# A change to a kernel

A Trainium2 kernel in raw Bass. Each change is traced through the code before it is run; then its result is given, and at the end why.

## The kernel

This version passes the check below. Parts that the changes do not touch are left out, as marked.

~~~python
from contextlib import ExitStack
import concourse.bass as bass
from concourse import mybir
P = 128
F32 = mybir.dt.float32
F32R = mybir.dt.float32r
I32 = mybir.dt.int32
ALU = mybir.AluOpType
ACT = mybir.ActivationFunctionType
AX_X = mybir.AxisListType.X
B, S, D = 64, 64, 512
H = 4 * D
R, KD = 3, 256
TOK = 512
NT = B * S // TOK
BT = TOK // S
DC = D // P
JH = H // P
NP = TOK // P
SCALE = float(D) ** -0.5
# ... lines 21 to 23 left out
QT, QA, QC, QM = DC, DC, JH, 2 * JH
# ... lines 25 to 28 left out
LATE = B - BT
NG = 2 * R
NPAIR = B // 2 + 2 * ((R - 1) // 2)
NSLOT = 2 * NPAIR
UNROLL = 4
LOOPS = (NPAIR - 3) // UNROLL
CB1, MB1, BP, CB2, MB2 = 0, JH, 2 * JH, 2 * JH + DC, 2 * JH + 2 * DC
NBIAS = 2 * JH + 3 * DC
def program(nc, xT, xk, w1c, w1m, w2c, w2m, wqT, wkT, wvT, wp, bias, target, role,
            wd, wu, bd, bu, gamma, beta, out):
    wa_dram = nc.dram_tensor("wa_blocks", (2 * DC, P, D), F32).ap()
    z_dram = nc.dram_tensor("z_by_batch", (B, P, DC * S), F32).ap()
    ctx = ExitStack()
    with ctx:
        def sb(name, shape, dt=F32, on=ctx):
# ... lines 44 to 49 stand in the diff
        ident = sb("ident", [P, P])
        ident_r = sb("ident_r", [P, P], F32R)
        iota_p = sb("iota_p", [P, DC])
        iota_f = sb("iota_f", [P, NSLOT])
        ohb = sb("ohb", [P, DC, B])
        first_t = sb("first_t", [1, NPAIR], I32)
        second_t = sb("second_t", [1, NPAIR], I32)
        role_t = sb("role_t", [1, NPAIR], I32)
        brow = sb("brow", [2, R, KD + D], F32R)
        mhalf = sb("mhalf", [P, 1])
        ones2f = sb("ones2f", [2, P])
# ... lines 61 to 74 stand in the diff
        h_hi, h_lo = hl("h", [P, 2, TOK], main)
        w2_hi, w2_lo = hl("w2", [P, W2_RING, D], main)
        w2_st = sb("w2_st", [P, W2_RING, D], on=main)
        w1_st = sb("w1_st", [P, W1_STAGE, D], on=main)
        w1_hi, w1_lo = hl("w1", [P, W1_RING, D], main)
        a_hi, a_lo = hl("a", [P, DC, TOK], main)
        c_hi, c_lo = hl("c", [P, DC, TOK], main)
        xr = sb("xr", [P, DC, TOK], on=main)
        zb = sb("zb", [P, BT, DC, S], on=main)
        hf = sb("hf", [P, 2, TOK], on=main)
        mx = sb("mx", [P, 1], on=main)
        nmx = sb("nmx", [P, 1], on=main)
        rs = sb("rs", [P, 1], on=main)
# ... lines 88 to 114 stand in the diff
        wu_hi, wu_lo = hl("wu", [P, R, KD // P, D])
        with ExitStack() as staging:
            l1_st = sb("l1_st", [P, R, DC * KD], on=staging)
        z_hi, z_lo = hl("z", [P, 4, DC, P])
        zs = sb("zs", [P, 4, 2, DC, S])
# ... lines 120 to 134 left out
        def bank(name):
            return ctx.enter_context(nc.psum_tensor(name, [P, 512], F32))
        hb = [bank("hb0"), bank("hb1")]
# ... lines 138 to 145 stand in the diff
        w1_loaded = [sem(f"w1_loaded{k}") for k in range(W1_STAGE)]
        w2_loaded = [sem(f"w2_loaded{k}") for k in range(W2_RING)]
        w1_hi_s, w1_lo_s = sem("w1_hi_split"), sem("w1_lo_split")
        w2_hi_s, w2_lo_s = sem("w2_hi_split"), sem("w2_lo_split")
# ... lines 150 to 162 stand in the diff
        const_in, const_s, pool_c = sem("constants_loaded"), sem("dve_constants"), sem("pool_constants")
        ohb_s, zero_p = sem("onehot_bias"), sem("p_exp_zeroed")
        qk_loaded = [sem(f"wq_wk_loaded{k}") for k in range(DC)]
        wv_loaded, wp_loaded = sem("wv_loaded"), sem("wp_loaded")
        qw_hi, qw_lo = sem("projection_hi"), sem("projection_lo")
        wa_mm, wa_out, wa_stored = sem("product_mm"), sem("product_out"), sem("product_stored")
        sort_in, sort_v, sort_mm, sorted_s = sem("roles_loaded"), sem("sort_vector"), sem("sort_mm"), sem("order_ready")
        l1_loaded, l1_hi, l1_lo = [sem("down_loaded"), sem("up_loaded")], sem("adapter_hi"), sem("adapter_lo")
        rows_loaded = sem("bias_rows_loaded")
        row_hi, row_lo, row_in = sem("bias_row_hi"), sem("bias_row_lo"), sem("bias_row_moved")
        gb_loaded, ones_s, mhalf_s = sem("gamma_beta_loaded"), sem("ones_ready"), sem("minus_half")
        zl = [sem(f"z_loaded{k}") for k in range(4)]
        zh_s, zl_s = sem("z_hi_split"), sem("z_lo_split")
        d_mm, gelu_s, ht_mm, ht_hi_s, ht_lo_s = sem("down_mm"), sem("gelu_done"), sem("ht_mm"), sem("ht_hi_ready"), sem("ht_lo_ready")
        u_mm, st_s, mv_s, ve_s = sem("up_mm"), sem("stats"), sem("mean_var"), sem("var_eps")
        rstd_s, nb_s, yn_s, yg_s, yo_s = sem("rstd"), sem("neg_mean_rstd"), sem("normalised"), sem("times_gamma"), sem("row_ready")
# ... lines 179 to 204 stand in the diff
            sp.wait_ge(wa_stored, 32)
            def load_w1(q, k, src, reuse=True):
# ... lines 207 to 284 left out
            for m in range(sp_loops * UNROLL, NPAIR):
                unit(m, m % 4, m + 6 < NPAIR)
            for s in range(2):
                uses = (NPAIR + 1 - s) // 2
                sp.wait_ge(b_stored[s], 16 * uses)
# ... lines 290 to 295 stand in the diff
            pool.wait_ge(pool_c, 2)
            pool.wait_ge(mhalf_s, 1)
            nc.gpsimd.affine_select(out=ident[:], in_=ident[:], compare_op=ALU.not_equal, fill=1.0,
                                    base=0, pattern=[[-1, P]], channel_multiplier=1).then_inc(pool_c, 1)
            nc.gpsimd.affine_select(out=before[:], in_=before[:], compare_op=ALU.is_gt, fill=0.0,
                                    base=0, pattern=[[1, B]], channel_multiplier=-1).then_inc(pool_c, 1)
            nc.gpsimd.iota(iota_p[:], pattern=[[P, DC]], base=0, channel_multiplier=1,
                           allow_small_or_imprecise_dtypes=True).then_inc(pool_c, 1)
            nc.gpsimd.iota(iota_f[:], pattern=[[1, NSLOT]], base=0, channel_multiplier=0,
                           allow_small_or_imprecise_dtypes=True).then_inc(pool_c, 1)
            nc.gpsimd.iota(even[:], pattern=[[2, B // 2]], base=0, channel_multiplier=0,
                           allow_small_or_imprecise_dtypes=True).then_inc(pool_c, 1)
# ... lines 308 to 322 stand in the diff
                    pool.wait_ge(xk_lo_s, i * NP + (NP + p - 1))
                    load_xk(i + 1, p)
                pool.wait_ge(x_lo_s, i * DC + 2 * DC)
                nxt = (i + 2) % NT
                pool.dma_start(x_st[:], xT[bass.ds(nxt, 1)].rearrange("o p c n -> (o p) c n")).then_inc(x_loaded, 16)
# ... lines 328 to 331 left out
                pool.dma_start(xr[:], xT[bass.ds(i + 1, 1)].rearrange("o p c n -> (o p) c n")).then_inc(xr_loaded, 16)
            pool.wait_ge(x_lo_s, (NT + 1) * DC)
            pool.dma_start(l1_st[:], wd.rearrange("p r k n -> p r (k n)")).then_inc(l1_loaded[0], 16)
            pool.wait_ge(l1_lo, R)
# ... lines 336 to 348 left out
            def store_first(n, slot):
# ... lines 350 to 352 left out
                pool.dma_start(dst, yo[0:S, slot, :]).then_inc(a_stored[slot], 16)
# ... lines 354 to 363 left out
            store_first(NPAIR - 1, (NPAIR - 1) % 2)
            for s in range(2):
                pool.wait_ge(a_stored[s], 16 * ((NPAIR + 1 - s) // 2))
        @block.scalar
# ... lines 368 to 377 stand in the diff
                else:
                    act.wait_ge(w1_loaded[k % W1_STAGE], (q - 2 * DC - k % W1_STAGE) * (16 // W1_STAGE) + 16)
                nc.scalar.copy(w1_hi[:, k % W1_RING, :], w1_st[:, k % W1_STAGE, :]).then_inc(w1_hi_s, 1)
            def split_w2(n, k):
                act.wait_ge(w2_loaded[k % W2_RING], (n - k % W2_RING) * (16 // W2_RING) + 16)
# ... lines 383 to 416 stand in the diff
                    nc.scalar.activation(a_hi[:, c, :], hb[c % 2][:], ACT.Identity,
                                         bias=bcol(BP + c)).then_inc(h_hi_s, 1)
                    split_w1(q + c + W1_AHEAD, pos + c + W1_AHEAD)
            def gelu(g, j, col):
# ... lines 421 to 423 left out
                nc.scalar.activation(hf[:, j % 2, :], hb[j % 2][:], ACT.Gelu,
                                     bias=bcol(col + j)).then_inc(h_hi_s, 1)
            def stage_c(g, q, pos, n, x_next):
                for j in range(JH):
                    split_w1(q + j + W1_AHEAD, pos + j + W1_AHEAD)
                    gelu(g, j, CB1)
                    split_w2(n + j + 1, j + 1)
                    if 4 <= j < 4 + DC:
                        split_x(x_next, j - 4)
# ... lines 433 to 446 left out
            def split_l1(j):
                for load, w, j0 in ((0, wd_hi, 4), (1, wu_hi, 10)):
                    if j0 <= j < j0 + R:
                        act.wait_ge(l1_loaded[load], 16)
                        nc.scalar.copy(w[:, j - j0].rearrange("p k n -> p (k n)"), l1_st[:, j - j0, :]).then_inc(l1_hi, 1)
            def split_z(n, slot):
                if isinstance(n, int) and n < 2:
                    act.wait_ge(l1_lo, 2 * R)
                act.wait_ge(zl[slot], (n - slot) * 8 + 32)
                nc.scalar.copy(z_hi[:, slot].rearrange("p c (k s) -> p c k s", k=2),
                               zs[:, slot].rearrange("p k c s -> p c k s")).then_inc(zh_s, 1)
            def cms_hi(t):
                for c in range(DC):
                    act.wait_ge(cf_s, t * DC + c + 1)
# ... lines 461 to 480 stand in the diff
                split_w1(QT + QA + j + W1_AHEAD, j + W1_AHEAD)
                gelu(2 * DC, j, CB1)
                if j == 0:
                    act.wait_ge(w2_loaded[1], 16)
                    nc.scalar.copy(w2_hi[:, 1, :], w2_st[:, 1, :]).then_inc(w2_hi_s, 1)
# ... lines 486 to 506 left out
            def gelu_pair(n, slot):
                act.wait_ge(d_mm, n + 1)
                nc.scalar.activation(hs[:, slot, :], d_ps[slot][:, 0:KD], ACT.Gelu).then_inc(gelu_s, 1)
            def normalise(n, slot):
                act.wait_ge(nb_s, n + 1)
                nc.scalar.activation(yn[:, slot, :], u_ps[slot][:], ACT.Identity, bias=nbias[:, slot:slot + 1],
                                     scale=rstd[:, slot:slot + 1]).then_inc(yn_s, 1)
# ... lines 514 to 522 stand in the diff
                        act.wait_ge(u_mm, n)
                    split_z(n + 3, (u + 3) % 4)
            gelu_pair(0, 0)
# ... lines 526 to 535 left out
        def _(dve):
            nc.vector.memset(pe_[:], 0.0).then_inc(zero_p, 1)
            nc.vector.memset(ones[:], 1.0).then_inc(const_s, 1)
            dve.wait_ge(pool_c, 7)
            nc.vector.tensor_copy(ident_r[:], ident[:]).then_inc(const_s, 1)
# ... lines 541 to 557 stand in the diff
                    dve.wait_ge(w1_lo_s, DC)
# ... lines 559 to 587 stand in the diff
                    link(nc.vector.tensor_scalar(flags[:], even[:], y_bank[0:B, NG + r:NG + r + 1], None, ALU.is_lt))
                    link(nc.vector.reduce_sum(half[:, r:r + 1], flags[:], AX_X))
                link(nc.vector.memset(start[:, 0:1], 0.0))
                for r in range(1, NG):
                    link(nc.vector.scalar_tensor_tensor(out=start[:, r:r + 1], in0=half[:, r - 1:r], scalar=2.0,
# ... lines 593 to 597 left out
            def sort_pairs():
# ... lines 599 to 606 left out
                nc.vector.tensor_copy(first_t[:], pick[:, 0]).then_inc(sorted_s, 1)
                nc.vector.tensor_copy(role_t[:], pick[:, 1]).then_inc(sorted_s, 1)
                nc.vector.tensor_copy(second_t[:], pick[:, 2]).then_inc(sorted_s, 1)
            def split_w1(q, k):
                dve.wait_ge(w1_hi_s, q + 1)
                nc.vector.tensor_tensor(w1_lo[:, k % W1_RING, :], w1_st[:, k % W1_STAGE, :],
                                        f32(w1_hi[:, k % W1_RING, :]), ALU.subtract).then_inc(w1_lo_s, 1)
            def split_w2(n, k):
                dve.wait_ge(w2_hi_s, n + 1)
                nc.vector.tensor_tensor(w2_lo[:, k % W2_RING, :], w2_st[:, k % W2_RING, :],
                                        f32(w2_hi[:, k % W2_RING, :]), ALU.subtract).then_inc(w2_lo_s, 1)
            def split_x(t, c):
# ... lines 619 to 631 stand in the diff
                nc.vector.reciprocal(rinv[:], rs[:]).then_inc(rinv_s, 1)
                dve.wait_ge(rinv_s, m + 1)
                nc.vector.tensor_scalar(pn[:], pe_[:], rinv[:], None, ALU.mult).then_inc(pn_s, 1)
            def split_xk(m, p):
# ... lines 636 to 659 stand in the diff
                                        ALU.subtract).then_inc(h_lo_s, 1)
            def stage_a(g, q, pos, between=None):
                for c in range(DC):
                    dve.wait_ge(h_hi_s, g + c + 1)
                    nc.vector.scalar_tensor_tensor(out=a_lo[:, c, :], in0=hb[c % 2][:], scalar=bcol(BP + c),
                                                   in1=f32(a_hi[:, c, :]), op0=ALU.add,
                                                   op1=ALU.subtract).then_inc(h_lo_s, 1)
# ... lines 667 to 675 left out
            def stage_c(g, q, pos, n, x_next, more={}):
                for j in range(JH):
                    split_w1(q + j + W1_AHEAD, pos + j + W1_AHEAD)
                    h_lo_half(g, j)
                    split_w2(n + j + 1, j + 1)
                    if 4 <= j < 4 + DC:
                        split_x(x_next, j - 4)
                    if j in more:
                        more[j]()
# ... lines 685 to 723 left out
            def add_x(t, c):
                dve.wait_ge(cf_s, t * DC + c + 1)
                dve.wait_ge(xr_loaded, t * 16 + 16)
                nc.vector.tensor_tensor(xr[:, c, :], xr[:, c, :], cf[:, c, :], ALU.add).then_inc(xr_sum, 1)
            def cms_lo(t, c):
                dve.wait_ge(c_hi_s, t * DC + c + 1)
                nc.vector.tensor_tensor(c_lo[:, c, :], cf[:, c, :], f32(c_hi[:, c, :]),
                                        ALU.subtract).then_inc(c_lo_s, 1)
            def z_chunk(t, c, n_end):
# ... lines 733 to 735 left out
                nc.vector.scalar_tensor_tensor(out=zt[:, c % 2, :], in0=acc[c][:], scalar=bcol(MB2 + c),
                                               in1=xr[:, c, :], op0=ALU.add, op1=ALU.add).then_inc(zt_s, 1)
                dve.wait_ge(zt_s, t * DC + c + 1)
                nc.vector.tensor_scalar(zb[:, :, c, :], batches(zt[:, c % 2, :]), 0.0, 1.0,
# ... lines 740 to 759 stand in the diff
                q = i * Q_ITER + Q_PRE
                n = i * (2 * JH) + JH
                t_lo_half(g, 0)
                split_w1(q + W1_AHEAD, W1_AHEAD)
# ... lines 764 to 847 left out
        def _(pe):
            def mm3(ps, w, x, first, last):
                nc.tensor.matmul(ps, w[0], x[0], start=first, stop=False)
                nc.tensor.matmul(ps, w[0], x[1], start=False, stop=False)
                return nc.tensor.matmul(ps, w[1], x[0], start=False, stop=last)
            def chunk(pair, k, cols):
                return [half[:, k, cols] for half in pair]
            ALL = slice(0, TOK)
            def w1_block(k, c):
                cols = slice(c * P, (c + 1) * P)
# ... lines 858 to 870 stand in the diff
                nc.tensor.matmul(y_bank[0:B, 0:NG], before[:], onehot[:], start=True, stop=True).then_inc(sort_mm, 1)
                nc.tensor.matmul(y_bank[0:B, NG:2 * NG], ones[:], onehot[:], start=True, stop=True).then_inc(sort_mm, 1)
            def sort_gather():
                pe.wait_ge(sort_v, 8 + 2 * NG + 1 + (NG - 1) + 4)
                for v in range(3):
                    ins = nc.tensor.matmul(y_bank[0:1, 64 + v * NSLOT:64 + (v + 1) * NSLOT], batch_f[:, v:v + 1],
                                           slot1[:], start=True, stop=True)
                ins.then_inc(sort_mm, 1)
            def project(g, c, w, x, first=None):
# ... lines 880 to 883 left out
                for k in range(DC):
                    ins = mm3(hb[c % 2][:], w1_block(w + c, k), chunk(x, k, ALL), k == 0, k == DC - 1)
                ins.then_inc(h_mm, 1)
            def half_step(pos, bank, kq, x, first, last, ready=None):
                for k in range(DC):
                    if ready is not None and k in (0, DC - 1):
                        pe.wait_ge(h_lo_s, ready - (k == 0))
                    ins = mm3(hb[bank][:], w1_block(pos + kq, k), chunk(x, k, ALL), first and k == 0, last and k == DC - 1)
                if last:
                    ins.then_inc(h_mm, 1)
            def second_layer(g_next, j, free=None):
                pe.wait_ge(h_lo_s, g_next)
                if free is not None:
                    pe.wait_ge(*free)
                for c in range(DC):
                    cols = slice(c * P, (c + 1) * P)
# ... lines 900 to 926 stand in the diff
                    if j:
                        second_layer(g + j, j - 1, free if j == 1 else None)
                    if j in more:
                        more[j]()
            def stage_m(g, pos, t, pair, flush=None):
# ... lines 932 to 935 left out
                pe.wait_ge(h_lo_s, g)
                half_step(pos, 1, 2, (a_hi, a_lo), True, False)
# ... lines 938 to 965 stand in the diff
            with pe.Fori(0, NT - 1) as i:
                g = i * G_ITER + G_PRE
                pe.wait_ge(x_lo_s, i * DC + 2 * DC)
                project(g, 0, 0, (x_hi, x_lo))
                second_layer(g, JH - 1)
                for c in range(1, DC):
# ... lines 972 to 978 stand in the diff
                    project(ga, c, QT + QM, (y_hi, y_lo))
                stage_c(ga + DC, (zt_s, i * DC + DC))
            g = (NT - 1) * G_ITER + G_PRE
            stage_m(g, 0, NT - 1, None, flush=lambda: second_layer(g, JH - 1))
# ... lines 983 to 989 stand in the diff
                return ap[:, bass.ds(r, 1)].rearrange("p o n -> p (o n)")
            def down(n, u):
# ... lines 992 to 995 left out
                for k in range(DC):
                    w = [rows(half[:, :, k, :], r) for half in (wd_hi, wd_lo)]
                    ins = mm3(ps, (z_hi[:, u % 4, k, :], z_lo[:, u % 4, k, :]), w, False, k == DC - 1)
                ins.then_inc(d_mm, 1)
            def turn(n, u, reuse):
                r = pair_role(n)
                pe.wait_ge(gelu_s, n + 1)
                for k in range(KD // P):
                    ins = nc.tensor.transpose(ht_ps[u % 2][:, k * P:(k + 1) * P], hs[:, u % 2, k * P:(k + 1) * P],
# ... lines 1005 to 1017 left out
            def up(n, u, r):
                pe.wait_ge(ht_lo_s, n + 1)
                for k in range(KD // P):
                    w = [rows(half[:, :, k, :], r) for half in (wu_hi, wu_lo)]
                    cols = slice(k * P, (k + 1) * P)
                    ins = mm3(u_ps[u % 2][:], (ht_hi[:, u % 2, cols], ht_lo[:, u % 2, cols]), w, False,
# ... lines 1024 to 1038 left out
def kernel(**inputs):
# ... lines 1040 to 1043 left out
    def rows(w):
# ... lines 1045 to 1077 left out
~~~

## The check

Each version is built for the chip and then run in the instruction-level simulator with its race detector on. The run must end, and the outputs must be finite and agree with the reference within bounds. A version can fail by a data race, a semaphore race, a deadlock, NaN or inf, wrong values, a read of memory that it has not written, or a refusal by the build. The simulator fills memory that was never written with NaN and refuses most reads of bytes that still belong to an earlier tile. The race detector takes semaphore waits and drains, with what follows from them, as order. Queue order serves between TensorE's matmuls and transposes, except in the row-tile case below; on another engine it does not order a compute instruction's write after an earlier compute instruction's read, whatever the distance. It also counts as data races, when nothing orders them, two engines on one PSUM bank and 32-partition quadrant, reads included; two matmuls from different row tiles of one tiling mode into one bank and quadrant; and two Pool instructions in which different Q7 cores both read or both write the same 16 partitions, the cores being counted from each operand's start partition. A wait on an engine's compute instruction covers its earlier compute instructions. Most reads of SBUF or PSUM bytes last written under another tensor's name are refused, padding included.

## Change 1, to the kernel above

~~~diff
--- before.py
+++ after.py
@@ -44,6 +44,8 @@
             return on.enter_context(nc.sbuf_tensor(name, shape, dt))
         def sem(name):
             return ctx.enter_context(nc.semaphore(name))
+        def f32(ap):
+            return ap.bitcast(F32)
         def hl(name, shape, on=ctx):
             return sb(name + "_hi", shape, F32R, on), sb(name + "_lo", shape, F32R, on)
         bias_sb = sb("bias_sb", [P, NBIAS])
@@ -61,14 +63,34 @@
         ones2 = sb("ones2", [2, P], F32R)
         early = ExitStack()
         x_st = sb("x_st", [P, DC, TOK], on=early)
-        x_hi, x_lo = hl("x", [P, DC, TOK], early)
+        x_hl = sb("x_hi_lo", [P, 2, DC, TOK], F32R, early)
+        x_hi, x_lo = x_hl[:, 0], x_hl[:, 1]
         xk_st = sb("xk_st", [P, 2, D], on=early)
         xk_hi, xk_lo = hl("xk", [P, D], early)
         t_hi, t_lo = hl("t", [P, DC, TOK], early)
         y_hi, y_lo = hl("y", [P, DC, TOK], early)
-        with ExitStack() as rows_made:
-            brow_f = sb("brow_f", [1, R, KD + D], on=rows_made)
-            brow_lo = sb("brow_lo", [1, R, KD + D], F32R, rows_made)
+        with ExitStack() as tile0:
+            rows_f = sb("rows_f", [R, KD + D], on=tile0)
+            rows_hi, rows_lo = hl("rows", [R, KD + D], tile0)
+            role_i = sb("role_i", [B, 1], I32, tile0)
+            role_f = sb("role_f", [B, 1], on=tile0)
+            batch_f = sb("batch_f", [B, 3], on=tile0)
+            group_f = sb("group_f", [B, 1], on=tile0)
+            onehot = sb("onehot", [B, NG], on=tile0)
+            before = sb("before", [B, B], on=tile0)
+            ones = sb("ones", [B, B], on=tile0)
+            even = sb("even", [B, B // 2], on=tile0)
+            flags = sb("flags", [B, B // 2], on=tile0)
+            half = sb("half", [B, NG], on=tile0)
+            start = sb("start", [B, NG], on=tile0)
+            rank_r = sb("rank_r", [B, NG], on=tile0)
+            rank = sb("rank", [B, 1], on=tile0)
+            slot1 = sb("slot1", [B, NSLOT], on=tile0)
+            slots = sb("slots", [1, 3, NPAIR, 2], on=tile0)
+            empty = sb("empty", [1, NPAIR, 2], on=tile0)
+            fill = sb("fill", [1, 3, NPAIR], on=tile0)
+            pick = sb("pick", [1, 3, NPAIR], on=tile0)
+            wv_st = sb("wv_st", [P, DC, D], on=tile0)
         main = ExitStack()
         cf = sb("cf", [P, DC, TOK], on=main)
         zt = sb("zt", [P, 2, TOK], on=main)
@@ -88,27 +110,11 @@
         rinv = sb("rinv", [P, 1], on=main)
         pe_ = sb("p_exp", [P, P], on=main)
         pn = sb("p_norm", [P, P], on=main)
-        pt_hi, pt_lo = hl("pt", [P, P], main)
+        s_sb = sb("s_sb", [P, S], on=main)
+        y_sb = sb("y_sb", [P, DC, P], on=main)
+        pt_hl = sb("pt_hi_lo", [P, 2, P], F32R, main)
         tgt_i = sb("tgt_i", [P, B], I32, main)
         tgt_f = sb("tgt_f", [P, B], on=main)
-        role_i = sb("role_i", [B, 1], I32, main)
-        role_f = sb("role_f", [B, 1], on=main)
-        batch_f = sb("batch_f", [B, 3], on=main)
-        group_f = sb("group_f", [B, 1], on=main)
-        onehot = sb("onehot", [B, NG], on=main)
-        before = sb("before", [B, B], on=main)
-        ones = sb("ones", [B, B], on=main)
-        even = sb("even", [B, B // 2], on=main)
-        flags = sb("flags", [B, B // 2], on=main)
-        half = sb("half", [B, NG], on=main)
-        start = sb("start", [B, NG], on=main)
-        rank_r = sb("rank_r", [B, NG], on=main)
-        rank = sb("rank", [B, 1], on=main)
-        slot1 = sb("slot1", [B, NSLOT], on=main)
-        slots = sb("slots", [1, 3, NPAIR, 2], on=main)
-        empty = sb("empty", [1, NPAIR, 2], on=main)
-        fill = sb("fill", [1, 3, NPAIR], on=main)
-        pick = sb("pick", [1, 3, NPAIR], on=main)
         main.close()
         early.close()
         wd_hi, wd_lo = hl("wd", [P, R, DC, KD])
@@ -138,8 +144,16 @@
         acc = [bank(f"acc{c}") for c in range(DC)]
         sp_bank = bank("scores")
         y_bank = bank("yb")
-        s_ps = sp_bank[:, 0:P]
-        pt_ps = sp_bank[:, P:2 * P]
+        def s_parts(bank):
+            return bank[:, 0:2 * P].rearrange("p (h n) -> p h n", h=2)
+        def pt_part(bank):
+            return bank[:, 2 * P:3 * P]
+        def y_parts(bank):
+            return bank[:].rearrange("p (c h n) -> p c h n", c=2, h=2)
+        s_banks = [sp_bank]
+        y_banks = [y_bank, y_bank]
+        s_banks0 = [sp_bank, hb[1]]
+        y_banks0 = [y_bank, hb[0]]
         d_ps = hb
         ht_ps = [sp_bank, y_bank]
         u_ps = acc
@@ -150,13 +164,14 @@
         h_mm = sem("h_mm")
         h_hi_s, h_lo_s = sem("h_hi_ready"), sem("h_lo_ready")
         acc_mm = sem("acc_mm")
+        x0_loaded = sem("x_of_tile0_loaded")
         x_loaded, x_hi_s, x_lo_s = sem("x_loaded"), sem("x_hi_split"), sem("x_lo_split")
         xk_loaded = [sem("xk_loaded0"), sem("xk_loaded1")]
         xk_hi_s, xk_lo_s = sem("xk_hi_split"), sem("xk_lo_split")
-        s_mm, mx_s, nmx_s, exp_s = sem("scores_mm"), sem("row_max"), sem("neg_max"), sem("exp_done")
+        s_mm, s_sum, mx_s, nmx_s, exp_s = sem("scores_mm"), sem("scores_summed"), sem("row_max"), sem("neg_max"), sem("exp_done")
         rinv_s, pn_s = sem("row_inverse"), sem("p_normalised")
         pt_mm, pt_hi_s, pt_lo_s = sem("pt_mm"), sem("pt_hi_ready"), sem("pt_lo_ready")
-        y_mm, y_hi_s, y_lo_s = sem("y_mm"), sem("y_hi_ready"), sem("y_lo_ready")
+        y_mm, y_sum, y_hi_s, y_lo_s = sem("y_mm"), sem("y_summed"), sem("y_hi_ready"), sem("y_lo_ready")
         cf_s, c_hi_s, c_lo_s = sem("cms_f32"), sem("cms_hi_ready"), sem("cms_lo_ready")
         xr_loaded, xr_sum = sem("xr_loaded"), sem("xr_summed")
         zt_s, z_ready, z_stored = sem("z_unclipped"), sem("z_ready"), sem("z_stored")
@@ -179,26 +194,24 @@
         a_stored = [sem("first_stored0"), sem("first_stored1")]
         b_stored = [sem("second_stored0"), sem("second_stored1")]
         zb_rows = zb[:].rearrange("p b c s -> p (b c s)").rearrange("p (k n) -> p k n", k=DC)
-        def f32(ap):
-            return ap.bitcast(F32)
         def bcol(col):
             return bias_sb[:, col:col + 1]
         block = ctx.enter_context(nc.Block())
         @block.sync
         def _(sp):
             for k in range(DC):
-                sp.dma_start(x_st[:, k, :], wqT[:, k, :]).then_inc(qk_loaded[k], 16)
+                sp.dma_start(xr[:, k, :], wqT[:, k, :]).then_inc(qk_loaded[k], 16)
                 sp.dma_start(zb_rows[:, k, :], wkT[:, k, :]).then_inc(qk_loaded[k], 16)
-            sp.dma_start(brow_f[:, :, 0:KD], bd).then_inc(rows_loaded, 16)
-            sp.dma_start(brow_f[:, :, KD:KD + D], bu).then_inc(rows_loaded, 16)
+            sp.dma_start(x_st[:], xT[0]).then_inc(x0_loaded, 16)
+            sp.dma_start(wv_st[:], wvT).then_inc(wv_loaded, 16)
             sp.dma_start(role_i[:], role).then_inc(sort_in, 16)
             sp.dma_start(bias_sb[:], bias).then_inc(const_in, 16)
             sp.dma_start(tgt_i[:], target.to_broadcast([P, B])).then_inc(const_in, 16)
-            sp.dma_start(xr[:], wvT).then_inc(wv_loaded, 16)
             sp.wait_ge(qw_lo, 2 * DC)
             sp.dma_start(zb_rows, wp).then_inc(wp_loaded, 16)
-            sp.wait_ge(row_lo, 1)
-            sp.dma_start(f32(brow[1:2]), f32(brow_lo[:])).then_inc(row_in, 16)
+            for r in range(R):
+                sp.dma_start(f32(brow[0:1, r, :]), f32(rows_hi[r:r + 1, :])).then_inc(row_in, 16)
+                sp.dma_start(f32(brow[1:2, r, :]), f32(rows_lo[r:r + 1, :])).then_inc(row_in, 16)
             for k in range(2):
                 sp.wait_ge(wa_out, DC * (k + 1))
                 sp.dma_start(wa_dram[k * DC:(k + 1) * DC].rearrange("j p n -> p j n"), w1_st[:]).then_inc(wa_stored, 16)
@@ -290,6 +303,8 @@
                 sp.wait_ge(a_stored[s], 16 * uses)
         @block.gpsimd
         def _(pool):
+            pool.dma_start(rows_f[:, 0:KD], bd).then_inc(rows_loaded, 16)
+            pool.dma_start(rows_f[:, KD:KD + D], bu).then_inc(rows_loaded, 16)
             nc.gpsimd.memset(ident[:], 0.0).then_inc(pool_c, 1)
             nc.gpsimd.memset(before[:], 1.0).then_inc(pool_c, 1)
             nc.gpsimd.memset(mhalf[:], -0.5).then_inc(mhalf_s, 1)
@@ -308,15 +323,12 @@
             def load_xk(t, p):
                 pool.dma_start(xk_st[:, p % 2, :], xk[bass.ds(t * NP + p, 1)].rearrange("o p d -> (o p) d")
                                ).then_inc(xk_loaded[p % 2], 16)
-            pool.wait_ge(qw_lo, 2 * DC)
-            pool.dma_start(x_st[:], xT[0]).then_inc(x_loaded, 16)
-            pool.wait_ge(qw_lo, 2 * DC + 1)
-            pool.dma_start(xr[:], xT[0]).then_inc(xr_loaded, 16)
+            pool.wait_ge(x0_loaded, 16)
             for p in range(NP):
                 if p >= 2:
                     pool.wait_ge(xk_lo_s, p - 1)
                 pool.dma_start(xk_st[:, p % 2, :], xk[p]).then_inc(xk_loaded[p % 2], 16)
-            pool.wait_ge(x_lo_s, DC)
+            pool.dma_start(xr[:], xT[0]).then_inc(xr_loaded, 16)
             pool.dma_start(x_st[:], xT[1]).then_inc(x_loaded, 16)
             with pool.Fori(0, NT - 1) as i:
                 for p in range(NP):
@@ -368,10 +380,8 @@
         def _(act):
             for k in range(DC):
                 act.wait_ge(qk_loaded[k], 32)
-                nc.scalar.copy(t_hi[:, k, :], x_st[:, k, :]).then_inc(qw_hi, 1)
+                nc.scalar.copy(t_hi[:, k, :], xr[:, k, :]).then_inc(qw_hi, 1)
                 nc.scalar.copy(y_hi[:, k, :], zb_rows[:, k, :]).then_inc(qw_hi, 1)
-            act.wait_ge(wv_loaded, 16)
-            nc.scalar.copy(a_hi[:], xr[:]).then_inc(qw_hi, 1)
             def split_w1(q, k):
                 if isinstance(q, int) and q < 2 * DC:
                     act.wait_ge(wa_out, DC if q < DC else 2 * DC)
@@ -383,34 +393,37 @@
                 act.wait_ge(acc_mm, n - 1)
                 nc.scalar.copy(w2_hi[:, k % W2_RING, :], w2_st[:, k % W2_RING, :]).then_inc(w2_hi_s, 1)
             def split_x(t, c):
-                act.wait_ge(x_loaded, t * 16 + 16)
+                if isinstance(t, int) and t == 0:
+                    act.wait_ge(x0_loaded, 16)
+                else:
+                    act.wait_ge(x_loaded, t * 16)
                 nc.scalar.copy(x_hi[:, c, :], x_st[:, c, :]).then_inc(x_hi_s, 1)
             def softmax(m):
                 act.wait_ge(nmx_s, m + 1)
                 for k in range(2):
                     r = slice(k * S, (k + 1) * S)
-                    ins = nc.scalar.activation(pe_[r, r], s_ps[r, r], ACT.Exp, bias=nmx[r, :], scale=SCALE,
+                    ins = nc.scalar.activation(pe_[r, r], s_sb[r, :], ACT.Exp, bias=nmx[r, :], scale=SCALE,
                                                accum_out=rs[r, :])
                 ins.then_inc(exp_s, 1)
             def split_xk(m, p):
                 act.wait_ge(xk_loaded[p % 2], (m - p % 2) * 8 + 16)
                 nc.scalar.copy(xk_hi[:], xk_st[:, p % 2, :]).then_inc(xk_hi_s, 1)
-            def split_pt(m):
+            def split_pt(m, bank):
                 act.wait_ge(pt_mm, m + 1)
-                nc.scalar.copy(pt_hi[:], pt_ps).then_inc(pt_hi_s, 1)
-            def split_y(m, p):
-                act.wait_ge(y_mm, m + 1)
-                nc.scalar.copy(y_hi[:, :, p * P:(p + 1) * P],
-                               y_bank[:].rearrange("p (c n) -> p c n", c=DC)).then_inc(y_hi_s, 1)
+                nc.scalar.copy(pt_hl[:, 0], pt_part(bank)).then_inc(pt_hi_s, 1)
+            def split_y(m, p, h):
+                act.wait_ge(y_sum, m * 2 + h + 1)
+                nc.scalar.copy(y_hi[:, 2 * h:2 * h + 2, p * P:(p + 1) * P], y_sb[:, 2 * h:2 * h + 2]).then_inc(y_hi_s, 1)
             def attention(m, s):
                 p = s // 4
                 if s % 4 == 0:
                     softmax(m + p)
                 if s % 4 == 1:
-                    split_pt(m + p)
+                    split_pt(m + p, sp_bank)
                     split_xk(m + p, p)
                 if s % 4 == 2:
-                    split_y(m + p, p)
+                    split_y(m + p, p, 0)
+                    split_y(m + p, p, 1)
             def stage_a(g, q, pos):
                 for c in range(DC):
                     act.wait_ge(h_mm, g + c + 1)
@@ -461,20 +474,31 @@
                     nc.scalar.copy(c_hi[:, c, :], cf[:, c, :]).then_inc(c_hi_s, 1)
             for c in range(DC):
                 split_x(0, c)
-            act.wait_ge(wp_loaded, 16)
-            nc.scalar.copy(c_hi[:], zb_rows).then_inc(qw_hi, 1)
             for k in range(DC):
                 split_w1(k, k)
-            act.wait_ge(zero_p, 1)
+            act.wait_ge(wv_loaded, 16)
             for c in range(DC):
                 act.wait_ge(h_mm, c + 1)
                 nc.scalar.copy(t_hi[:, c, :], hb[c % 2][:]).then_inc(h_hi_s, 1)
-            for s in range(JH):
-                attention(0, s)
-            for k in range(DC):
+                if c == 0:
+                    act.wait_ge(wp_loaded, 16)
+                nc.scalar.copy(a_hi[:, c, :], wv_st[:, c, :]).then_inc(qw_hi, 1)
+                nc.scalar.copy(c_hi[:, c, :], zb_rows[:, c, :]).then_inc(qw_hi, 1)
+            act.wait_ge(zero_p, 1)
+            softmax(0)
+            for p in range(NP):
+                split_pt(p, s_banks0[p % 2])
+                split_xk(p, p)
+                if p + 1 < NP:
+                    softmax(p + 1)
+                else:
+                    for k in range(2):
+                        split_w1(DC + k, DC + k)
+                split_y(p, p, 0)
+                split_y(p, p, 1)
+            for k in range(2, DC):
                 split_w1(DC + k, DC + k)
             stage_a(DC, QT, QT)
-            act.wait_ge(row_in, 16)
             act.wait_ge(w2_loaded[0], 16)
             nc.scalar.copy(w2_hi[:, 0, :], w2_st[:, 0, :]).then_inc(w2_hi_s, 1)
             for j in range(JH):
@@ -514,9 +538,12 @@
             def unit(n, u, z, d, norm):
                 act.wait_ge(ht_mm, n + 1)
                 nc.scalar.copy(ht_hi[:, u % 2, :], ht_ps[u % 2][:, 0:KD]).then_inc(ht_hi_s, 1)
+                early = isinstance(n, int) and n == 1
+                if early:
+                    gelu_pair(n + 1, (u + 1) % 2)
                 if norm:
                     normalise(n - 1, (u - 1) % 2)
-                if d:
+                if d and not early:
                     gelu_pair(n + 1, (u + 1) % 2)
                 if z:
                     if norm:
@@ -541,17 +568,16 @@
             def split_projection(n, lo, hi, src):
                 dve.wait_ge(qw_hi, n + 1)
                 nc.vector.tensor_tensor(lo, src, f32(hi), ALU.subtract).then_inc(qw_lo, 1)
-            for k in range(DC):
-                split_projection(2 * k, t_lo[:, k, :], t_hi[:, k, :], x_st[:, k, :])
-                split_projection(2 * k + 1, y_lo[:, k, :], y_hi[:, k, :], zb_rows[:, k, :])
             nc.vector.memset(ones2f[:], 1.0).then_inc(ones_s, 1)
             dve.wait_ge(ones_s, 1)
             nc.vector.tensor_copy(ones2[:], ones2f[:]).then_inc(ones_s, 1)
             dve.wait_ge(rows_loaded, 32)
-            nc.vector.tensor_copy(brow[0:1], brow_f[:]).then_inc(row_hi, 1)
+            nc.vector.tensor_copy(rows_hi[:], rows_f[:]).then_inc(row_hi, 1)
             dve.wait_ge(row_hi, 1)
-            nc.vector.tensor_tensor(brow_lo[:], brow_f[:], f32(brow[0:1]), ALU.subtract).then_inc(row_lo, 1)
-            split_projection(2 * DC, a_lo[:], a_hi[:], xr[:])
+            nc.vector.tensor_tensor(rows_lo[:], rows_f[:], f32(rows_hi[:]), ALU.subtract).then_inc(row_lo, 1)
+            for k in range(DC):
+                split_projection(2 * k, t_lo[:, k, :], t_hi[:, k, :], xr[:, k, :])
+                split_projection(2 * k + 1, y_lo[:, k, :], y_hi[:, k, :], zb_rows[:, k, :])
             def product(m):
                 dve.wait_ge(wa_mm, m + 1)
                 if m == DC:
@@ -559,29 +585,29 @@
                     dve.wait_ge(wa_stored, 16)
                 k = m % DC
                 nc.vector.tensor_copy(w1_st[:, :, k * P:(k + 1) * P],
-                                      hb[m % 2][:].rearrange("p (j n) -> p j n", j=DC)).then_inc(wa_out, 1)
-            for m in range(DC):
-                product(m)
-            dve.wait_ge(const_in, 32)
-            nc.vector.tensor_copy(tgt_f[:], tgt_i[:]).then_inc(const_s, 1)
-            dve.wait_ge(const_s, 3)
-            for c in range(DC):
-                nc.vector.tensor_scalar(ohb[:, c, :], tgt_f[:], iota_p[:, c:c + 1], bcol(CB2 + c),
-                                        ALU.is_equal, ALU.add).then_inc(ohb_s, 1)
+                                      acc[k][:].rearrange("p (j n) -> p j n", j=DC)).then_inc(wa_out, 1)
+            def onehot_bias():
+                dve.wait_ge(const_in, 32)
+                nc.vector.tensor_copy(tgt_f[:], tgt_i[:]).then_inc(const_s, 1)
+                dve.wait_ge(const_s, 3)
+                for c in range(DC):
+                    nc.vector.tensor_scalar(ohb[:, c, :], tgt_f[:], iota_p[:, c:c + 1], bcol(CB2 + c),
+                                            ALU.is_equal, ALU.add).then_inc(ohb_s, 1)
             did = [0]
             def link(ins):
                 did[0] += 1
                 ins.then_inc(sort_v, 1)
                 dve.wait_ge(sort_v, did[0])
-            dve.wait_ge(sort_in, 16)
-            link(nc.vector.tensor_copy(role_f[:], role_i[:]))
-            link(nc.vector.tensor_scalar(role_f[:], role_f[:], 0.0, float(R - 1), ALU.max, ALU.min))
-            link(nc.vector.tensor_copy(batch_f[:, 0:1], iota_p[0:B, 0:1]))
-            link(nc.vector.memset(batch_f[:, 1:2], 1.0))
-            link(nc.vector.tensor_copy(batch_f[:, 2:3], role_f[:]))
-            link(nc.vector.tensor_scalar(group_f[:], batch_f[:, 0:1], float(LATE), float(R), ALU.is_ge, ALU.mult))
-            link(nc.vector.tensor_tensor(group_f[:], group_f[:], role_f[:], ALU.add))
-            link(nc.vector.tensor_scalar(onehot[:], iota_f[0:B, 0:NG], group_f[:], None, ALU.is_equal))
+            def sort_groups():
+                dve.wait_ge(sort_in, 16)
+                link(nc.vector.tensor_copy(role_f[:], role_i[:]))
+                link(nc.vector.tensor_scalar(role_f[:], role_f[:], 0.0, float(R - 1), ALU.max, ALU.min))
+                link(nc.vector.tensor_copy(batch_f[:, 0:1], iota_p[0:B, 0:1]))
+                link(nc.vector.memset(batch_f[:, 1:2], 1.0))
+                link(nc.vector.tensor_copy(batch_f[:, 2:3], role_f[:]))
+                link(nc.vector.tensor_scalar(group_f[:], batch_f[:, 0:1], float(LATE), float(R), ALU.is_ge, ALU.mult))
+                link(nc.vector.tensor_tensor(group_f[:], group_f[:], role_f[:], ALU.add))
+                link(nc.vector.tensor_scalar(onehot[:], iota_f[0:B, 0:NG], group_f[:], None, ALU.is_equal))
             def sort_slots():
                 dve.wait_ge(sort_mm, 2)
                 for r in range(NG):
@@ -619,13 +645,16 @@
                 dve.wait_ge(x_hi_s, t * DC + c + 1)
                 nc.vector.tensor_tensor(x_lo[:, c, :], x_st[:, c, :], f32(x_hi[:, c, :]),
                                         ALU.subtract).then_inc(x_lo_s, 1)
-            def row_max(m):
+            def row_max(m, bank):
                 dve.wait_ge(s_mm, m + 1)
+                parts = s_parts(bank).rearrange("p h n -> p n h")
                 for k in range(2):
                     r = slice(k * S, (k + 1) * S)
-                    ins = nc.vector.reduce_max(mx[r, :], s_ps[r, r], AX_X)
-                    ins.then_inc(mx_s, 1)
-                dve.wait_ge(mx_s, m * 2 + 2)
+                    ins = nc.vector.reduce_sum(s_sb[r, :], parts[r, r, :], AX_X)
+                ins.then_inc(s_sum, 1)
+                dve.wait_ge(s_sum, m + 1)
+                nc.vector.reduce_max(mx[:], s_sb[:], AX_X).then_inc(mx_s, 1)
+                dve.wait_ge(mx_s, m + 1)
                 nc.vector.tensor_scalar(nmx[:], mx[:], -SCALE, None, ALU.mult).then_inc(nmx_s, 1)
             def normalise_p(m):
                 dve.wait_ge(exp_s, m + 1)
@@ -636,24 +665,26 @@
                 dve.wait_ge(xk_hi_s, m + 1)
                 nc.vector.tensor_tensor(xk_lo[:], xk_st[:, p % 2, :], f32(xk_hi[:]),
                                         ALU.subtract).then_inc(xk_lo_s, 1)
-            def split_pt(m):
+            def split_pt(m, bank):
                 dve.wait_ge(pt_hi_s, m + 1)
-                nc.vector.tensor_tensor(pt_lo[:], pt_ps, f32(pt_hi[:]), ALU.subtract).then_inc(pt_lo_s, 1)
-            def split_y(m, p):
-                dve.wait_ge(y_hi_s, m + 1)
-                cols = slice(p * P, (p + 1) * P)
-                nc.vector.tensor_tensor(y_lo[:, :, cols], y_bank[:].rearrange("p (c n) -> p c n", c=DC),
-                                        f32(y_hi[:, :, cols]), ALU.subtract).then_inc(y_lo_s, 1)
+                nc.vector.tensor_tensor(pt_hl[:, 1], pt_part(bank), f32(pt_hl[:, 0]), ALU.subtract).then_inc(pt_lo_s, 1)
+            def split_y(m, p, h, bank):
+                dve.wait_ge(y_mm, m * 2 + h + 1)
+                nc.vector.reduce_sum(y_sb[:, 2 * h:2 * h + 2], y_parts(bank).rearrange("p c h n -> p c n h"), AX_X).then_inc(y_sum, 1)
+                dve.wait_ge(y_hi_s, m * 2 + h + 1)
+                half = (slice(None), slice(2 * h, 2 * h + 2), slice(p * P, (p + 1) * P))
+                nc.vector.tensor_tensor(y_lo[half], y_sb[:, 2 * h:2 * h + 2], f32(y_hi[half]), ALU.subtract).then_inc(y_lo_s, 1)
             def attention(m, s):
                 p = s // 4
                 if s % 4 == 0:
-                    row_max(m + p)
+                    row_max(m + p, sp_bank)
                     normalise_p(m + p)
                 if s % 4 == 1:
-                    split_pt(m + p)
+                    split_pt(m + p, sp_bank)
                     split_xk(m + p, p)
                 if s % 4 == 2:
-                    split_y(m + p, p)
+                    for h in range(2):
+                        split_y(m + p, p, h, y_banks[h])
             def t_lo_half(g, c):
                 dve.wait_ge(h_hi_s, g + c + 1)
                 nc.vector.tensor_tensor(t_lo[:, c, :], hb[c % 2][:], f32(t_hi[:, c, :]),
@@ -740,20 +771,36 @@
                                         ALU.max, ALU.min).then_inc(z_ready, 1)
             for c in range(DC):
                 split_x(0, c)
-            split_projection(2 * DC + 1, c_lo[:], c_hi[:], zb_rows)
+            for m in range(DC):
+                product(m)
             for k in range(DC):
                 split_w1(k, k)
             for c in range(DC):
                 t_lo_half(0, c)
-            for s in range(JH):
-                attention(0, s)
-                if s % 4 == 0:
-                    product(DC + s // 4)
-            for k in range(DC):
+                split_projection(2 * DC + 2 * c, a_lo[:, c, :], a_hi[:, c, :], wv_st[:, c, :])
+                split_projection(2 * DC + 2 * c + 1, c_lo[:, c, :], c_hi[:, c, :], zb_rows[:, c, :])
+            row_max(0, s_banks0[0])
+            normalise_p(0)
+            product(DC)
+            for p in range(NP):
+                split_pt(p, s_banks0[p % 2])
+                split_xk(p, p)
+                if p + 1 < NP:
+                    row_max(p + 1, s_banks0[(p + 1) % 2])
+                    normalise_p(p + 1)
+                    product(DC + p + 1)
+                else:
+                    for k in range(2):
+                        split_w1(DC + k, DC + k)
+                for h in range(2):
+                    split_y(p, p, h, y_banks0[h])
+                if p == 1:
+                    sort_groups()
+            for k in range(2, DC):
                 split_w1(DC + k, DC + k)
             stage_a(DC, QT, QT)
             split_w2(0, 0)
-            stage_c(2 * DC, QT + QA, 0, 0, 1, {6: sort_slots, 12: sort_pairs})
+            stage_c(2 * DC, QT + QA, 0, 0, 1, {2: onehot_bias, 6: sort_slots, 12: sort_pairs})
             dve.wait_ge(ohb_s, DC)
             with dve.Fori(0, NT - 1) as i:
                 g = i * G_ITER + G_PRE
@@ -858,13 +905,13 @@
                 return w1_hi[:, k % W1_RING, cols], w1_lo[:, k % W1_RING, cols]
             def product(m):
                 lhs, rhs = ((t_hi, t_lo), (y_hi, y_lo)) if m < DC else ((a_hi, a_lo), (c_hi, c_lo))
-                if m >= 2:
-                    pe.wait_ge(wa_out, m - 1)
                 rows = slice((m % DC) * P, (m % DC + 1) * P)
+                if m == DC:
+                    pe.wait_ge(wa_out, DC)
                 for k in range(DC):
                     if m % DC == 0:
-                        pe.wait_ge(qw_lo, 2 * k + 2 if m < DC else 2 * DC + 2)
-                    ins = mm3(hb[m % 2][:], chunk(lhs, k, rows), chunk(rhs, k, ALL), k == 0, k == DC - 1)
+                        pe.wait_ge(qw_lo, m // DC * 2 * DC + 2 * k + 2)
+                    ins = mm3(acc[m % DC][:], chunk(lhs, k, rows), chunk(rhs, k, ALL), k == 0, k == DC - 1)
                 ins.then_inc(wa_mm, 1)
             def sort_counts():
                 pe.wait_ge(sort_v, 8)
@@ -900,27 +947,47 @@
                     ins = mm3(acc[c][:], (w2_hi[:, j % W2_RING, cols], w2_lo[:, j % W2_RING, cols]),
                               (h_hi[:, j % 2, :], h_lo[:, j % 2, :]), j == 0, j == JH - 1)
                 ins.then_inc(acc_mm, 1)
-            def scores(m, p):
+            def scores(m, p, bank):
                 cols = slice(p * P, (p + 1) * P)
+                wide = s_parts(bank)
+                rest = wide[:, 1]
                 for k in range(DC):
-                    ins = mm3(s_ps, chunk((t_hi, t_lo), k, cols), chunk((x_hi, x_lo), k, cols), k == 0, k == DC - 1)
+                    if k:
+                        nc.tensor.matmul(rest, t_lo[:, k, cols], x_hi[:, k, cols], start=False, stop=False)
+                    ins = nc.tensor.matmul(wide, t_hi[:, k, cols], x_hl[:, :, k, cols], start=k == 0,
+                                           stop=k == DC - 1)
+                    if k == 0:
+                        nc.tensor.matmul(rest, t_lo[:, k, cols], x_hi[:, k, cols], start=False, stop=False)
                 ins.then_inc(s_mm, 1)
-            def attention(m, s):
+            def turn_p(m, bank):
+                pe.wait_ge(pn_s, m + 1)
+                nc.tensor.transpose(pt_part(bank), pn[:], ident[:]).then_inc(pt_mm, 1)
+            def values(m, h, bank):
+                if h == 0:
+                    pe.wait_ge(pt_lo_s, m + 1)
+                    pe.wait_ge(xk_lo_s, m + 1)
+                    if not isinstance(m, int) or m:
+                        pe.wait_ge(y_lo_s, m * 2)
+                elif bank is y_bank:
+                    pe.wait_ge(y_sum, m * 2 + 1)
+                wide = y_parts(bank)
+                for c in range(2):
+                    cols = slice((2 * h + c) * P, (2 * h + c + 1) * P)
+                    nc.tensor.matmul(wide[:, c], xk_hi[:, cols], pt_hl[:], start=True, stop=False)
+                    ins = nc.tensor.matmul(wide[:, c, 1], xk_lo[:, cols], pt_hl[:, 0], start=False, stop=True)
+                ins.then_inc(y_mm, 1)
+            def attention(m, s, before_second_layer):
                 p = s // 4
+                if before_second_layer:
+                    if s % 4 == 2:
+                        values(m + p, 0, y_banks[0])
+                    return
                 if s % 4 == 0:
-                    scores(m + p, p)
+                    scores(m + p, p, sp_bank)
                 if s % 4 == 1:
-                    pe.wait_ge(pn_s, m + p + 1)
-                    nc.tensor.transpose(pt_ps, pn[:], ident[:]).then_inc(pt_mm, 1)
+                    turn_p(m + p, sp_bank)
                 if s % 4 == 2:
-                    pe.wait_ge(pt_lo_s, m + p + 1)
-                    pe.wait_ge(xk_lo_s, m + p + 1)
-                    if not isinstance(m, int) or m + p:
-                        pe.wait_ge(y_lo_s, m + p)
-                    for c in range(DC):
-                        cols = slice(c * P, (c + 1) * P)
-                        ins = mm3(y_bank[:, cols], (xk_hi[:, cols], xk_lo[:, cols]), (pt_hi[:], pt_lo[:]), True, True)
-                    ins.then_inc(y_mm, 1)
+                    values(m + p, 1, y_banks[1])
             def stage_c(g, free, more={}):
                 for j in range(JH):
                     half_step(0, j % 2, j, (a_hi, a_lo), True, True, g if j == 0 else None)
@@ -938,28 +1005,35 @@
                 pe.wait_ge(c_lo_s, t * DC + DC)
                 half_step(pos, 0, 1, (c_hi, c_lo), False, True)
                 if pair is not None:
-                    attention(pair, 0)
+                    attention(pair, 0, False)
                 half_step(pos, 1, 3, (c_hi, c_lo), False, True)
                 second_layer(g + 1, 0, (cf_s, t * DC + DC))
                 if pair is not None:
-                    attention(pair, 1)
+                    attention(pair, 1, False)
                 for j in range(2, JH):
                     half_step(pos, j % 2, 2 * j, (a_hi, a_lo), True, False)
                     half_step(pos, j % 2, 2 * j + 1, (c_hi, c_lo), False, True)
+                    if pair is not None:
+                        attention(pair, j, True)
                     second_layer(g + j, j - 1)
                     if pair is not None:
-                        attention(pair, j)
+                        attention(pair, j, False)
             for m in range(DC):
                 product(m)
             pe.wait_ge(x_lo_s, DC)
             for c in range(DC):
                 project(0, c, 0, (x_hi, x_lo), first=c + 1 if c < 2 else None)
             pe.wait_ge(h_lo_s, DC)
-            for s in range(JH):
-                attention(0, s)
-                if s % 4 == 0:
-                    product(DC + s // 4)
-            pe.wait_ge(y_lo_s, NP)
+            scores(0, 0, s_banks0[0])
+            product(DC)
+            for p in range(NP):
+                turn_p(p, s_banks0[p % 2])
+                if p + 1 < NP:
+                    scores(p + 1, p + 1, s_banks0[(p + 1) % 2])
+                    product(DC + p + 1)
+                for h in range(2):
+                    values(p, h, y_banks0[h])
+            pe.wait_ge(y_lo_s, 2 * NP)
             for c in range(DC):
                 project(DC, c, QT, (y_hi, y_lo), first=QT + c + 1 if c < 2 else None)
             stage_c(2 * DC, None, {4: sort_counts, 10: sort_gather})
@@ -972,7 +1046,7 @@
                     project(g, c, 0, (x_hi, x_lo))
                 stage_m(g + DC, QT, i, i * NP + NP)
                 ga = g + DC + JH
-                pe.wait_ge(y_lo_s, i * NP + 2 * NP)
+                pe.wait_ge(y_lo_s, i * (2 * NP) + 4 * NP)
                 project(ga, 0, QT + QM, (y_hi, y_lo))
                 second_layer(ga, JH - 1)
                 for c in range(1, DC):
@@ -983,7 +1057,7 @@
             second_layer(g + JH, JH - 1)
             pe.wait_ge(l1_lo, 2 * R)
             pe.wait_ge(ones_s, 2)
-            pe.wait_ge(row_in, 16)
+            pe.wait_ge(row_in, 2 * R * 16)
             def pair_role(n):
                 return pe.value_load(role_t[0:1, bass.ds(n, 1)], min_val=0, max_val=R - 1)
             def rows(ap, r):
~~~

### Trace

1. Hunks in order.
- `f32` moves up. `x_hi`/`x_lo` become views of `x_hl`.
- `rows_made` becomes `tile0`, holding `rows_f`, `rows_hi`, `rows_lo`, the sort tensors and `wv_st`.
- `main` loses the sort tensors and gains `s_sb`, `y_sb`, `pt_hl`.
- Bank helpers; tile 0 also uses `hb[1]` for scores and `hb[0]` for values.
- New semaphores `x0_loaded`, `s_sum`, `y_sum`.
- sync: wq goes to `xr`, x of tile 0 to `x_st`, wv to `wv_st`; six row DMAs on `row_in`; `sp.wait_ge(row_lo, 1)` goes.
- Pool: row loads; fewer waits before `x_st`/`xr` loads.
- ScalarE: tile 0 reordered; `act.wait_ge(row_in, 16)` goes.
- ScalarE adapter: `gelu_pair` earlier at n == 1.
- VectorE: rows first, products out of `acc`, partial sums, reordered tile 0.
- TensorE: wide score and value matmuls, products in `acc`, `row_in` wait 96.

2. Scores. k=0: `wide` with start=True writes 256 columns (hi·hi, hi·lo), then `rest` adds lo·hi with its bits set. k=1..3: `rest`, then `wide`; the last instruction is `wide` at k=3 and carries `s_mm`. `reduce_sum(s_sb[r, :], parts[r, r, :])` adds both halves over a 64×64 block, one PSUM input. The three products are complete.

3. Values. For c=0 and c=1, `start=True` on `wide[:, c]`, then an accumulate into `wide[:, c, 1]`. Does c=1's start clear bits that c=0 still needs? c=0's sum has finished by then, and only bits are cleared, not data, as the Trainium skill's PSUM page states. The 512 columns fill one bank. Values stay right.

4. Tile 0 banks. `scores(1)` writes `hb[1]` after `pe.wait_ge(h_lo_s, DC)`, so projection reads are over. `scores(2)` reuses `sp_bank` after `turn_p(1)` waited `pn_s` 2; VectorE issued `split_pt(0)` before `normalise_p(1)`, and that waited on ScalarE's `pt_hi_s`. `values(p, 1)` in `hb[0]`: from p=1, `y_lo_s` 2p precedes it. The later `project(DC, ...)` waits `y_lo_s` 8. No conflict. In the loop both halves use `y_bank`; `pe.wait_ge(y_sum, m * 2 + 1)` guards the second.

5. SBUF reuse in attention. `s_sb` is rewritten by `row_max(m+1)` after `normalise_p(m)` waited `exp_s`. `y_sb` is rewritten after VectorE waited `y_hi_s`, which covers ScalarE's read, and `y_mm` of `values(m+1, ...)`, which come after TensorE waited `y_lo_s` 2(m+1), which covers VectorE's own read. `pt_hl` for m+1 waits `pt_mm` m+2, a transpose issued after `values(m, 1)`. Ordered.

6. Deadlock in tile 0? sync: `qw_lo` 8 comes from VectorE's eight splits, fed by `qk_loaded`. ScalarE waits `wp_loaded` after t_hi[0]; sync issues it after `qw_lo` 8. TensorE `product(DC)` needs `qw_lo` up to 8+8=16, given by VectorE in the c loop. VectorE's `product(DC)` needs `wa_mm` 5, issued after `scores(0)`. ScalarE's `split_w1(DC)` needs `wa_out` 8, made at p=2 by `product(DC + 3)`. No cycle. The n == 1 reorder of `gelu_pair` depends on left-out TensorE lines; no guess is made.

7. Loads of x. `x_st` of tile 1 is issued after Pool waited `xk_lo_s` 2, a VectorE instruction later than `split_x(0, c)` for every c; the same wait covers `xr`. For t=1 the wait is `x_loaded` 16, met by that load only. Consistent.

8. Row DMAs: may they start before `rows_lo` exists? VectorE writes `rows_hi`, `rows_lo`, then the eight projection splits; sync issues the row DMAs after `sp.wait_ge(qw_lo, 2 * DC)`, and a wait covers that engine's earlier instructions. The removed `row_lo` wait is replaced. `row_in` reaches 6·16 = 96 = 2·R·16.

   `bd` into `rows_f[:, 0:KD]`: the wrapper giving its shape is left out, so legality of [3, 256] cannot be closed here.

9. Where does `tile0` lie? It opens after `early`, and its `with` closes before `main` allocates `cf`. So it starts where `cf` starts. `rows_f` 768·4 = 3072 bytes at 0, `rows_hi` 3072..6144, `rows_lo` 6144..9216. `cf` is 4·512·4 = 8192 bytes at 0..8192, `zt` 8192..12288, `h_hi`/`h_lo` 12288..20480. `rows_hi` lies wholly inside `cf`; `rows_lo` runs through the rest of `cf` into `zt`, on partitions 0 to 2. The sort tensors run about 9216..12284 under `zt`; `wv_st` then lies under `h`.

10. Sort tensors: TensorE's reads end at `sort_mm`, which VectorE waits for in the sort steps, before `zt` is written. `wv_st`: ScalarE and VectorE reads end before `qw_lo` 16, which TensorE awaits before any second-stage work. Closed.

11. Row tensors: what orders writes into `cf` after the DMA reads of `rows_hi` and `rows_lo`? Readers: `sp.dma_start(f32(brow[0:1, r, :]), f32(rows_hi[r:r + 1, :])).then_inc(row_in, 16)` and its `rows_lo` twin. Before, ScalarE waited `row_in` 16 ahead of the first gelu; gelu feeds h, then `acc`, then `cf`, so every `cf` write followed. That line is gone. The one printed wait left is `pe.wait_ge(row_in, 2 * R * 16)`, after the last tile's `second_layer`, long after the first `cf` write (`cf_s` 1..4, tile 0).

12. Could another semaphore carry the order? sync next waits `wa_out` 4 and 8 from VectorE, issues the `wa_dram` stores, and waits `wa_stored` 32. Those are other DMAs; the skill's DMA page says completion is not FIFO per issuing engine, so `wa_stored` and `w1_loaded` say nothing of row DMAs. `wp_loaded` belongs to a DMA issued earlier. The exact `cf` writing lines are left out, yet the diff changes no unseen line, and the full count 96 is awaited in print only by TensorE at the end. So the VectorE write of `cf` on partitions 0..2 is unordered with six DMA reads. In time the small reads probably finish first, so values may come out right; the missing order remains.

13. Weighing. Scores, values, banks and waits in tile 0 hold up. The lost `row_in` wait leaves a write-after-read over shared bytes on every schedule, which a detector built on semaphore order should report when `cf` of tile 0 is written. Lesser doubts are the shape of `bd` and a detector that lets a later DMA of the queue cover earlier ones. The forecast is a data race between the row DMAs and `cf`.

Verdict before the run: it fails with a data race (chance of passing: 33 in 100).

### Result

The version read memory that it had not written, or went out of bounds.

~~~text
RuntimeError: Attempt to read data for sbuf tensor h_hi (id: 52) accessed memory that's potentially conflicting with
  - pick (line 44, 
~~~

## Trying a fix

The cut message names a read of h_hi whose bytes belong to pick; line 44 is where sb allocates. h_hi starts at 8192 + 4096 = 12288, behind cf and zt. The rows take 9216 bytes. Unpadded, the sort tensors end at 12284, but rounded up to 32 bytes each, likely the allocator's rule, they take 3296, so pick covers 12096..12512. VectorE writes pick in sort_pairs at j == 12, while h_hi is live. Moving the sort tensors from main to tile0 set this off. They must end before h. rows_f is dead before h is written, so it can take the place beside h. Separately, step 11's lost row_in wait must come back, since the row DMAs read bytes that cf reuses.

~~~diff
--- before.py
+++ after.py
@@ -71,5 +71,4 @@
         y_hi, y_lo = hl("y", [P, DC, TOK], early)
         with ExitStack() as tile0:
-            rows_f = sb("rows_f", [R, KD + D], on=tile0)
             rows_hi, rows_lo = hl("rows", [R, KD + D], tile0)
             role_i = sb("role_i", [B, 1], I32, tile0)
@@ -91,4 +90,5 @@
             fill = sb("fill", [1, 3, NPAIR], on=tile0)
             pick = sb("pick", [1, 3, NPAIR], on=tile0)
+            rows_f = sb("rows_f", [R, KD + D], on=tile0)
             wv_st = sb("wv_st", [P, DC, D], on=tile0)
         main = ExitStack()
@@ -500,4 +500,5 @@
                 split_w1(DC + k, DC + k)
             stage_a(DC, QT, QT)
+            act.wait_ge(row_in, 2 * R * 16)
             act.wait_ge(w2_loaded[0], 16)
             nc.scalar.copy(w2_hi[:, 0, :], w2_st[:, 0, :]).then_inc(w2_hi_s, 1)
~~~

The sort tensors now end at 6144 + 3296 = 9440, under cf and zt, which are first written after the sort. rows_f ends at 12512 and is last read before the projection splits, so h_hi may reuse its tail. wv_st keeps its place and the total is unchanged. The row wait asks for 96 from six DMAs that need only qw_lo 8, so it closes no cycle. A hidden fault in left-out lines, such as the early gelu_pair, is the main risk. Chance of passing: 80 in 100.

The patched version passed the check.

The pass confirms that `pick` no longer meets `h_hi`; the patched version was not run on a chip. It cures that fault and gives up nothing of the change except the removal of ScalarE's `row_in` wait. No run tested the `row_in` hunk alone. That the wait "must come back" is too strong: the later `wa_dram` stores, which sync waits for, can order the row reads as well, as told below. "They must end before h" is too strong: beside h, in `main`, would also do. That `cf` and `zt` are first written after the sort rests in part on left-out lines.

## Why change 1 failed

The check's section gives the rule: most reads of SBUF or PSUM bytes last written under another tensor's name are refused, padding included. The earlier kernel kept the sort tensors in `main`, each beside h with bytes of its own, so no padding could make them meet. A chip could be harmed too: with the 32-byte rounding inferred above, `pick` and h share live bytes on partition 0, and nothing stops the sort from overwriting part of h before TensorE has read it.

The trace in hindsight. Step 9 went wrong: "The sort tensors run about 9216..12284 under `zt`". It packed the tensors with no padding and accepted a 4-byte margin without asking what rounding does. Five tensors (`role_i`, `role_f`, `batch_f`, `group_f`, `rank`) are not multiples of 8 bytes, so 8-byte rounding alone adds 20 and crosses 12288.

Step 10 then closed the sort tensors against `zt` only, through `sort_mm`. That count does not free `pick`: `nc.vector.tensor_copy(first_t[:], pick[:, 0])` and its two companions read it inside `sort_pairs`, placed at j = 12 of `stage_c`, when the h slots are already cycling. The sizes, the allocation order and that dictionary were printed.

Steps 11 to 13 feared another fault, the lost `row_in` wait before `cf` is written. Step 12 went wrong in saying that `wa_stored` and `w1_loaded` "say nothing of row DMAs", and step 13 in calling the accesses unordered on every schedule. Within one ring a later packet's write comes after an earlier packet's read. The `wa_dram` stores span 128 partitions, which by the Trainium skill's DMA page use all 16 engines, and sync issues them after the row DMAs. Their full count, `sp.wait_ge(wa_stored, 32)`, therefore also covers the row reads, and it precedes the later weight loads on which `cf` depends. The first run stopped elsewhere, and the patched version has `act.wait_ge(row_in, 2 * R * 16)`, so no run shows whether the check would report a race without that wait.

To carry over. When scratch tensors are moved into a region that later tensors reuse, add up the layout with padding, and compare each scratch tensor's last use with the first use of every tensor it may touch, including the one just past a margin of a few bytes.
